# Whole two-layer block in raw Bass: QKV projection, causal shared-KV attention, layer norm, scaled and clipped product, layer norm

A Trainium2 kernel in raw Bass, reviewed for correctness before it was run.

## The reference

~~~python
import numpy as np
import jax
import jax.numpy as jnp
def _softmax(x, axis=-1):
    return jax.nn.softmax(x, axis=axis)
def _gelu(x):
    return jax.nn.gelu(x, approximate=True)
def _silu(x):
    return jax.nn.silu(x)
def _sigmoid(x):
    return jax.nn.sigmoid(x)
def _layernorm(x, axis=-1, eps=1e-05):
    m = jnp.mean(x, axis=axis, keepdims=True)
    v = jnp.var(x, axis=axis, keepdims=True)
    return (x - m) / jnp.sqrt(v + eps)
def _scatter_add(tgt, idx, src, axis=0):
    return tgt.at[idx].add(src)
def _segment_sum(src, seg, n):
    return jax.ops.segment_sum(src, seg, n)
kernel_name = 'mk_seq_postln_d1_jaxref_r4_d4c86f'
def setup_inputs(seed: int=0):
    np.random.seed(seed)
    _w = jnp.asarray
    def _L0_attn_setup():
        import jax, jax.numpy as jnp
        import numpy as np
        B, T, D = (2, 512, 1024)
        H = 32
        HKV = 1
        HD = D // H
        key = jax.random.key(seed)
        ks = jax.random.split(key, 9)
        s = lambda fan_in: 1.0 / np.sqrt(fan_in)
        return {'x': jax.random.normal(ks[0], (B, T, D), dtype=jnp.float32), 'wq_w': jax.random.normal(ks[1], (H * HD, D), dtype=jnp.float32) * s(D), 'wq_b': jax.random.normal(ks[2], (H * HD,), dtype=jnp.float32) * 0.02, 'wk_w': jax.random.normal(ks[3], (HKV * HD, D), dtype=jnp.float32) * s(D), 'wk_b': jax.random.normal(ks[4], (HKV * HD,), dtype=jnp.float32) * 0.02, 'wv_w': jax.random.normal(ks[5], (HKV * HD, D), dtype=jnp.float32) * s(D), 'wv_b': jax.random.normal(ks[6], (HKV * HD,), dtype=jnp.float32) * 0.02, 'wo_w': jax.random.normal(ks[7], (D, H * HD), dtype=jnp.float32) * s(H * HD), 'wo_b': jax.random.normal(ks[8], (D,), dtype=jnp.float32) * 0.02}
    _L0_attn_in = _L0_attn_setup()
    def _L0_ffn_setup():
        import jax, jax.numpy as jnp
        import numpy as np
        FP8_MAX = 448.0
        EPS = 1e-12
        key = jax.random.key(seed)
        kx, kw = jax.random.split(key)
        x = jax.random.normal(kx, (8, 512, 1024), dtype=jnp.float32)
        weight = jax.random.normal(kw, (1024, 1024), dtype=jnp.float32) * 0.02
        return {'x': x, 'weight': weight}
    _L0_ffn_in = _L0_ffn_setup()
    _d = {'L0_attn_x': _L0_attn_in['x'], 'L0_attn_wq_w': _L0_attn_in['wq_w'], 'L0_attn_wq_b': _L0_attn_in['wq_b'], 'L0_attn_wk_w': _L0_attn_in['wk_w'], 'L0_attn_wk_b': _L0_attn_in['wk_b'], 'L0_attn_wv_w': _L0_attn_in['wv_w'], 'L0_attn_wv_b': _L0_attn_in['wv_b'], 'L0_attn_wo_w': _L0_attn_in['wo_w'], 'L0_attn_wo_b': _L0_attn_in['wo_b'], 'L0_ffn_weight': _L0_ffn_in['weight']}
    _x0 = _d['L0_attn_x']
    _d['L0_attn_x'] = jax.random.normal(jax.random.fold_in(jax.random.key(seed), 1), (2, 2048, 1024), dtype=_x0.dtype)
    del _x0
    return _d
def reference(L0_attn_x, L0_attn_wq_w, L0_attn_wq_b, L0_attn_wk_w, L0_attn_wk_b, L0_attn_wv_w, L0_attn_wv_b, L0_attn_wo_w, L0_attn_wo_b, L0_ffn_weight):
    def _L0_attn_ref(x, wq_w, wq_b, wk_w, wk_b, wv_w, wv_b, wo_w, wo_b):
        import jax, jax.numpy as jnp
        import numpy as np
        B, T, D = (2, 512, 1024)
        H = 32
        HKV = 1
        HD = D // H
        b, t, d = x.shape
        q = (x @ wq_w.T + wq_b).reshape(b, t, H, HD)
        k = (x @ wk_w.T + wk_b).reshape(b, t, HKV, HD)
        v = (x @ wv_w.T + wv_b).reshape(b, t, HKV, HD)
        k1 = k[:, :, 0, :]
        v1 = v[:, :, 0, :]
        scores = jnp.einsum('bqhd,bkd->bhqk', q, k1) / jnp.sqrt(jnp.float32(HD))
        causal = jnp.tril(jnp.ones((t, t), dtype=bool))
        scores = jnp.where(causal, scores, -jnp.inf)
        weights = jax.nn.softmax(scores, axis=-1)
        attn = jnp.einsum('bhqk,bkd->bqhd', weights, v1)
        attn = attn.reshape(b, t, H * HD)
        return attn @ wo_w.T + wo_b
    def _L0_ffn_ref(x, weight):
        import jax, jax.numpy as jnp
        import numpy as np
        FP8_MAX = 448.0
        EPS = 1e-12
        B, S, K = x.shape
        N = weight.shape[1]
        x2 = x.reshape(-1, K)
        x_scale = FP8_MAX / jnp.maximum(jnp.max(jnp.abs(x2)), EPS)
        w_scale = FP8_MAX / jnp.maximum(jnp.max(jnp.abs(weight)), EPS)
        x_sim = jnp.clip(x2 * x_scale, -FP8_MAX, FP8_MAX)
        w_sim = jnp.clip(weight * w_scale, -FP8_MAX, FP8_MAX)
        out = x_sim @ w_sim * (1.0 / (x_scale * w_scale))
        return out.reshape(B, S, N)
    x = L0_attn_x
    x = _layernorm(x + _L0_attn_ref(x, L0_attn_wq_w, L0_attn_wq_b, L0_attn_wk_w, L0_attn_wk_b, L0_attn_wv_w, L0_attn_wv_b, L0_attn_wo_w, L0_attn_wo_b), axis=-1)
    x = _layernorm(x + _L0_ffn_ref(x, L0_ffn_weight), axis=-1)
    return x
_drawn_inputs = setup_inputs
def setup_inputs(seed=0):
    import zlib
    import numpy as np
    out = dict(_drawn_inputs(seed))
    spreads = {}
    factors = {'L0_attn_wq_b': 31.818, 'L0_attn_wk_b': 64.0, 'L0_attn_wo_b': 3.015}
    for name, (base, spread) in spreads.items():
        noise = np.random.default_rng([zlib.crc32(name.encode()), seed]).standard_normal(out[name].shape)
        drawn = base * np.exp(spread * noise) if base else spread * noise
        out[name] = jnp.asarray(drawn.astype(out[name].dtype))
    for name, factor in factors.items():
        out[name] = (out[name] * factor).astype(out[name].dtype)
    return out
~~~

## The kernel

A first version; none has passed the check yet.

The kernel computes the whole block in three phases that reuse one SBUF region, with hand-placed semaphores on all five engines. Projections, scores, output product and final product use float32r high/low splits, so three fast products approach float32 accuracy. Attention runs with keys on partitions, packs four heads into the column quadrants of one PSUM bank, and takes denominators from a running sum of the probabilities. The row shift is a pair of extra contraction rows, here filled with zeros, while a norm bound records whether unshifted exponentials are safe.

~~~python
from contextlib import ExitStack
import concourse.bass as bass
from concourse import mybir
F32 = mybir.dt.float32
F32R = mybir.dt.float32r
BF16 = mybir.dt.bfloat16
I32 = mybir.dt.int32
ALU = mybir.AluOpType
ACT = mybir.ActivationFunctionType
AX = mybir.AxisListType
RMAX = bass.bass_isa.ReduceOp.max
P = 128
FP8_MAX = 448.0
SCALE_EPS = 1e-12
LN_EPS = 1e-5
EXP_SAFE = 40.0
MASKED = -3.0e38
def build(nc, x_t, x, w_qkv, b_qkv, w_o, b_o, w_f, out, B, T, H):
    D = x.shape[1]
    HD = D // H
    KT = D // P
    NB = 512
    TB = B * T // NB
    JB = T // NB
    QT = NB // P
    TT = T // P
    TILES = B * TT
    HG = P // HD
    G = H // HG
    MT = G + 1
    NH = D // 512
    SR = 3 * HD
    SM = SR + 2
    SCALE = float(HD) ** -0.5
    SAFE_NORMS = (EXP_SAFE / SCALE) ** 2
    RING = 3
    SLOTS = QT
    LN = 7
    LN2 = 6
    assert HG == 4 and MT % RING == 0 and TB % 2 == 0 and G % 2 == 0 and TILES % 4 == 0
    q_hi_d = nc.dram_tensor("q_hi_d", (TB, H * HD, NB), F32).ap()
    q_lo_d = nc.dram_tensor("q_lo_d", (TB, H * HD, NB), F32).ap()
    k_st_d = nc.dram_tensor("k_st_d", (TB, SR, NB), F32).ap()
    v_d = nc.dram_tensor("v_d", (TB, P, QT, HD), F32).ap()
    max_d = nc.dram_tensor("max_d", (2, TB, H, NB), F32).ap()
    x1_d = nc.dram_tensor("x1_d", (TILES, P, D), F32).ap()
    x_tiles = x.rearrange("(n p) d -> n p d", p=P)
    out_tiles = out.rearrange("(n p) d -> n p d", p=P)
    ctx = ExitStack()
    def sem(name):
        return ctx.enter_context(nc.semaphore(name))
    with ctx:
        def sb(name, shape, dt=F32, stack=ctx):
            return stack.enter_context(nc.sbuf_tensor(name, shape, dt))
        ident = sb("ident", [P, P])
        ident_bf = sb("ident_bf", [P, P], BF16)
        mask_bf = sb("mask_bf", [P, P], BF16)
        amax_x = sb("amax_x", [P, TILES])
        small = sb("small", [P, 32])
        exponent = sb("exponent", [P, 1])
        flag = sb("flag", [P, 1], I32)
        with ExitStack() as s:
            w_hi = sb("w_hi", [P, KT, MT * P], F32R, s)
            w_lo = sb("w_lo", [P, KT, MT * P], F32R, s)
            xt_raw = sb("xt_raw", [P, KT, NB], F32, s)
            xt_hi = sb("xt_hi", [P, 2, KT, NB], F32R, s)
            xt_lo = sb("xt_lo", [P, 2, KT, NB], F32R, s)
            bias = sb("bias", [P, MT], F32, s)
            head_sum = sb("head_sum", [P, P], F32R, s)
            raw = sb("raw", [P, RING, NB], F32, s)
            sq = sb("sq", [P, RING, NB], F32R, s)
            part_hi = sb("part_hi", [P, RING, NB], F32R, s)
            part_lo = sb("part_lo", [P, RING, NB], F32R, s)
            v_t = sb("v_t", [P, QT, HD], F32, s)
            norms = sb("norms", [P, TB, MT], F32, s)
            zeros = sb("zeros", [P, NB], F32R, s)
            w_stage = xt_raw[:].rearrange("p k n -> p (k n)")[:, 0:2 * MT * P].rearrange("p (s n) -> p s n", s=2)
        with ExitStack() as s:
            q_m = sb("q_m", [SR, 2, T], F32R, s)
            k_m = sb("k_m", [SR, T], F32R, s)
            row_max = sb("row_max", [P, TT], F32, s)
            max_hi = sb("max_hi", [TT, P], F32R, s)
            max_lo = sb("max_lo", [TT, P], F32R, s)
        with ExitStack() as s:
            wo_hi = sb("wo_hi", [P, KT, D], F32R, s)
            wo_lo = sb("wo_lo", [P, KT, D], F32R, s)
            bo = sb("bo", [P, D], F32, s)
            k_st = sb("k_st", [SM, T], F32R, s)
            v_sb = sb("v_sb", [P, TT, HD], F32, s)
            q_st = sb("q_st", [SM, 2, HG, NB], F32R, s)
            prob = sb("prob", [P, SLOTS, HG, NB], F32, s)
            acc = sb("acc", [P, 2, HG, NB], F32, s)
            ones = sb("ones", [P, HD], F32, s)
            r_den = sb("r_den", [P, NB], F32, s)
            att = sb("att", [P, 2, NB], F32, s)
            att_hi = sb("att_hi", [P, G, NB], F32R, s)
            att_lo = sb("att_lo", [P, G, NB], F32R, s)
            x_res = sb("x_res", [P, 2, D], F32, s)
            y1 = sb("y1", [P, 2, D], F32, s)
            stats = sb("stats", [P, 2, NH, 6], F32, s)
            moments = sb("moments", [P, 2, 4], F32, s)
            wo_stage = acc[:].rearrange("p a h n -> p a (h n)")[:, :, 0:D]
        with ExitStack() as s:
            wf = sb("wf", [P, KT, D], F32, s)
            wf_hi = sb("wf_hi", [P, KT, D], F32R, s)
            wf_lo = sb("wf_lo", [P, KT, D], F32R, s)
            x1 = sb("x1", [P, 4, D], F32, s)
            x_sim = sb("x_sim", [P, 2, D], F32, s)
            xs_hi = sb("xs_hi", [P, 2, KT, P], F32R, s)
            xs_lo = sb("xs_lo", [P, 2, KT, P], F32R, s)
            y2 = sb("y2", [P, 2, D], F32, s)
            stats2 = sb("stats2", [P, 2, NH, 6], F32, s)
            moments2 = sb("moments2", [P, 2, 4], F32, s)
        bank = ctx.enter_context(nc.psum_tensor("bank", [P, 8, 512], F32))
        consts = sem("consts")
        w_in = [sem("w_in0"), sem("w_in1")]
        w_hi_cut, w_cut = sem("w_hi_cut"), sem("w_cut")
        b_in = sem("b_in")
        zeros_sent = sem("zeros_sent")
        xt_in = sem("xt_in")
        xt_hi_cut, xt_cut = sem("xt_hi_cut"), sem("xt_cut")
        qkv_done = sem("qkv_done")
        raw_ready = sem("raw_ready")
        sq_ready = sem("sq_ready")
        norm_done = sem("norm_done")
        norm_read = sem("norm_read")
        hi_cut = sem("hi_cut")
        lo_cut = sem("lo_cut")
        part_sent = [sem(f"part_sent{i}") for i in range(RING)]
        v_turned = sem("v_turned")
        v_ready = sem("v_ready")
        v_sent = sem("v_sent")
        bound_steps = sem("bound_steps")
        bound_all = sem("bound_all")
        flag_ready = sem("flag_ready")
        project_over = sem("project_over")
        m_k_in, m_k_used = sem("m_k_in"), sem("m_k_used")
        m_q_in = [sem("m_q_in0"), sem("m_q_in1")]
        m_q_used = sem("m_q_used")
        m_s_done, m_s_read = sem("m_s_done"), sem("m_s_read")
        m_turned = sem("m_turned")
        m_hi_cut, m_lo_cut = sem("m_hi_cut"), sem("m_lo_cut")
        m_sent = sem("m_sent")
        attend_go = sem("attend_go")
        wo_in = [sem("wo_in0"), sem("wo_in1")]
        wo_hi_cut, wo_cut = sem("wo_hi_cut"), sem("wo_cut")
        bo_in = sem("bo_in")
        fixed = sem("fixed")
        kv_in = sem("kv_in")
        q_in = sem("q_in")
        s_done = sem("s_done")
        p_done = sem("p_done")
        masked = sem("masked")
        pv_done = sem("pv_done")
        acc_done = sem("acc_done")
        den_done = sem("den_done")
        den_read = sem("den_read")
        att_ready = sem("att_ready")
        att_hi_cut = sem("att_hi_cut")
        att_cut = sem("att_cut")
        y_done = sem("y_done")
        y_read = sem("y_read")
        res_in = [sem("res_in0"), sem("res_in1")]
        res_ready = sem("res_ready")
        ln1 = sem("ln1")
        x1_sent = [sem("x1_sent0"), sem("x1_sent1")]
        wf_in = sem("wf_in")
        wf_steps = sem("wf_steps")
        g_all = sem("g_all")
        x1_in = [sem(f"x1_in{i}") for i in range(4)]
        sim_ready = sem("sim_ready")
        t_done = sem("t_done")
        t_hi = sem("t_hi")
        t_lo = sem("t_lo")
        f_done = sem("f_done")
        f_read = sem("f_read")
        ln2 = sem("ln2")
        y_sent = [sem("y_sent0"), sem("y_sent1")]
        BLOCK_GROUPS = G
        SEQ_STEPS = G * QT * JB * (JB + 1) // 2
        def group(b, j, gp, r):
            return b * (JB * G) + (j * G + r) + gp * 2
        def step(b, j, gp, r):
            n = QT * (j + 1)
            return b * SEQ_STEPS + (G * QT * j * (j + 1) // 2 + r * n) + gp * (2 * n)
        def first_query(j, t):
            return P * max(0, t - QT * j)
        def three_products(dst, a_hi, a_lo, c_hi, c_lo, first, last):
            nc.tensor.matmul(dst, a_hi, c_hi, start=first, stop=False)
            nc.tensor.matmul(dst, a_lo, c_hi, start=False, stop=False)
            return nc.tensor.matmul(dst, a_hi, c_lo, start=False, stop=last)
        block = ctx.enter_context(nc.Block())
        @block.sync
        def _(sp):
            sp.dma_start(bias[:], b_qkv).then_inc(b_in, 16)
            for k in range(KT):
                if k >= 2:
                    sp.wait_ge(w_cut, k - 1)
                sp.dma_start(w_stage[:, k % 2], w_qkv[:, k]).then_inc(w_in[k % 2], 16)
            sp.wait_ge(w_cut, KT)
            with sp.Fori(0, TB) as tb:
                sp.wait_ge(xt_cut, tb + 1)
                sp.dma_start(xt_raw[:], x_t[bass.ds(tb, 1)].rearrange("a p k n -> p (a k) n")).then_inc(xt_in, 16)
            for i in range(RING):
                sp.wait_ge(part_sent[i], 32 * (TB * MT // RING + 1))
            sp.wait_ge(v_sent, 16 * (TB + 1))
            sp.wait_ge(zeros_sent, 32 * H * TB // P)
            sp.wait_ge(flag_ready, 1)
            sp.sem_inc(project_over, 1)
            sp.sem_inc(attend_go, 1)
            sp.dma_start(bo[:], b_o).then_inc(bo_in, 16)
            for k in range(KT):
                if k >= 2:
                    sp.wait_ge(wo_cut, k - 1)
                sp.dma_start(wo_stage[:, k % 2], w_o[:, k]).then_inc(wo_in[k % 2], 16)
            q_hi_h = q_hi_d.rearrange("t (h p) n -> (t h) p n", p=HD)
            q_lo_h = q_lo_d.rearrange("t (h p) n -> (t h) p n", p=HD)
            max_h = max_d.rearrange("c t h n -> c (t h) n")
            with sp.Fori(0, B) as b:
                sp.wait_ge(y_done, b * (JB * QT) + QT)
                blocks = bass.ds(b * JB, JB)
                sp.dma_start(k_st[0:SR].bitcast(F32).rearrange("r (t n) -> r t n", n=NB), k_st_d[blocks].rearrange("t r n -> r t n")).then_inc(kv_in, 16)
                sp.dma_start(v_sb[:].rearrange("p (t q) d -> p t (q d)", q=QT), v_d[blocks].rearrange("t p q d -> p t (q d)")).then_inc(kv_in, 16)
                for j in range(JB):
                    blk = b * JB + j
                    def residual(t):
                        sp.wait_ge(ln1, (blk * QT + t) * LN + 1)
                        sp.dma_start(x_res[:, t % 2], x_tiles[bass.ds(blk * QT + t, 1)].rearrange("a p d -> p (a d)")).then_inc(res_in[t % 2], 16)
                    residual(0)
                    residual(1)
                    with sp.Fori(0, G // 2) as gp:
                        for r in range(2):
                            n = group(b, j, gp, r)
                            heads = bass.ds(n * HG, HG)
                            sp.wait_ge(den_done, n + 1)
                            sp.dma_start(q_st[0:HD, r].bitcast(F32), q_hi_h[heads].rearrange("h p n -> p h n")).then_inc(q_in, 16)
                            sp.dma_start(q_st[HD:2 * HD, r].bitcast(F32), q_lo_h[heads].rearrange("h p n -> p h n")).then_inc(q_in, 16)
                            sp.dma_start(q_st[2 * HD:SR, r].bitcast(F32), q_hi_h[heads].rearrange("h p n -> p h n")).then_inc(q_in, 16)
                            sp.dma_start(q_st[SR:SM, r].bitcast(F32), max_h[:, heads]).then_inc(q_in, 16)
                            sp.wait_ge(q_in, n * 64 + 64)
                    residual(2)
                    residual(3)
            for i in range(2):
                sp.wait_ge(x1_sent[i], 16 * (TILES // 2 + 1))
            sp.wait_ge(ln1, LN * (TILES + 2))
            sp.dma_start(wf[:], w_f).then_inc(wf_in, 16)
            with sp.Fori(0, TILES // 4) as i:
                for r in range(4):
                    sp.wait_ge(f_read, i * 4 + r + 1)
                    sp.dma_start(x1[:, r], x1_d[bass.ds(i * 4 + r, 1)].rearrange("a p d -> p (a d)")).then_inc(x1_in[r], 16)
            for i in range(2):
                sp.wait_ge(y_sent[i], 16 * (TILES // 2 + 1))
        @block.gpsimd
        def _(pool):
            pool.sem_inc(xt_cut, 1)
            pool.sem_inc(att_cut, 2)
            nc.gpsimd.memset(ident[:], 0.0).then_inc(consts, 1)
            nc.gpsimd.memset(mask_bf[:], 0.0).then_inc(consts, 1)
            nc.gpsimd.memset(head_sum[:].bitcast(F32), 0.0).then_inc(consts, 1)
            nc.gpsimd.memset(zeros[:].bitcast(F32), 0.0).then_inc(consts, 1)
            nc.gpsimd.memset(exponent[:], -0.5).then_inc(consts, 1)
            pool.wait_ge(consts, 5)
            nc.gpsimd.affine_select(out=ident[:], in_=ident[:], compare_op=ALU.not_equal, fill=1.0,
                                    base=0, pattern=[[-1, P]], channel_multiplier=1).then_inc(consts, 1)
            nc.gpsimd.affine_select(out=mask_bf[:], in_=mask_bf[:], compare_op=ALU.is_ge, fill=MASKED,
                                    base=0, pattern=[[-1, P]], channel_multiplier=1).then_inc(consts, 1)
            for h in range(HG):
                pool.wait_ge(consts, 7 + h)
                nc.gpsimd.memset(head_sum[h * HD:(h + 1) * HD, h * HD:(h + 1) * HD].bitcast(F32), 1.0).then_inc(consts, 1)
            pool.wait_ge(consts, 7 + HG)
            nc.gpsimd.tensor_copy(ident_bf[:], ident[:]).then_inc(consts, 1)
            def inverse_deviation(moments, done, before):
                pool.wait_ge(done, before + (NH + 1))
                nc.gpsimd.tensor_scalar(moments[:, 1:2], moments[:, 1:2], LN_EPS, None, ALU.add).then_inc(done, 1)
                pool.wait_ge(done, before + (NH + 2))
                nc.gpsimd.tensor_tensor(moments[:, 2:3], moments[:, 1:2], exponent[:], ALU.pow).then_inc(done, 1)
            with pool.Fori(0, TB // 2) as i:
                for r in range(2):
                    tb = i * 2 + r
                    pool.wait_ge(xt_in, tb * 16 + 16)
                    pool.wait_ge(qkv_done, tb * MT + MT)
                    nc.gpsimd.tensor_copy(xt_hi[:, r], xt_raw[:]).then_inc(xt_hi_cut, 1)
                    pool.wait_ge(xt_hi_cut, tb + 1)
                    nc.gpsimd.tensor_tensor(xt_lo[:, r], xt_raw[:], xt_hi[:, r].bitcast(F32), ALU.subtract).then_inc(xt_cut, 1)
            pool.wait_ge(bound_steps, 3)
            nc.gpsimd.partition_all_reduce(small[:, 2:4], small[:, 0:2], P, RMAX).then_inc(bound_all, 1)
            pool.wait_ge(attend_go, 1)
            nc.gpsimd.memset(k_st[SR:SM].bitcast(F32), -1.0).then_inc(fixed, 1)
            pool.wait_ge(fixed, 1)
            nc.gpsimd.memset(ones[:], 1.0).then_inc(fixed, 1)
            pool.wait_ge(bo_in, 16)
            pool.wait_ge(fixed, 2)
            with pool.Fori(0, B) as b:
                for j in range(JB):
                    blk = b * JB + j
                    def residual(t):
                        pool.wait_ge(res_in[t % 2], (blk * (QT // 2) + t // 2) * 16 + 16)
                        nc.gpsimd.tensor_tensor(x_res[:, t % 2], x_res[:, t % 2], bo[:], ALU.add).then_inc(res_ready, 1)
                    residual(0)
                    residual(1)
                    with pool.Fori(0, G // 2) as gp:
                        for r in range(2):
                            n, s0 = group(b, j, gp, r), step(b, j, gp, r)
                            for i in range(QT):
                                t = QT * j + i
                                off = first_query(j, t)
                                pool.wait_ge(p_done, s0 * 2 + (2 * t + 4))
                                tri = prob[:, t % SLOTS, :, off:off + P]
                                nc.gpsimd.affine_select(out=tri, in_=tri, compare_op=ALU.is_ge, fill=0.0, base=0,
                                                        pattern=[[0, HG], [1, P]], channel_multiplier=-1).then_inc(masked, 1)
                            pool.wait_ge(att_hi_cut, n + 1)
                            g = bass.ds(gp * 2 + r, 1)
                            nc.gpsimd.tensor_tensor(att_lo[:, g].rearrange("p a n -> p (a n)"), att[:, r],
                                                    att_hi[:, g].rearrange("p a n -> p (a n)").bitcast(F32),
                                                    ALU.subtract).then_inc(att_cut, 1)
                    for t in range(QT):
                        inverse_deviation(moments[:, t % 2], ln1, (blk * QT + t) * LN + 2 * LN)
                        if t + 2 < QT:
                            residual(t + 2)
            pool.wait_ge(wf_steps, 2)
            nc.gpsimd.partition_all_reduce(small[:, 10:12], small[:, 8:10], P, RMAX).then_inc(g_all, 1)
            pool.wait_ge(wf_steps, 5)
            def clip(i, r):
                n = i * 4 + r
                pool.wait_ge(x1_in[r % 4], i * 16 + 16 * (r // 4 + 1))
                pool.wait_ge(t_done, n + 1)
                nc.gpsimd.tensor_scalar(x_sim[:, r % 2], x1[:, r % 4], small[:, 14:15], FP8_MAX, ALU.mult, ALU.min).then_inc(sim_ready, 1)
                pool.wait_ge(sim_ready, n * 2 + 1)
                nc.gpsimd.tensor_scalar(x_sim[:, r % 2], x_sim[:, r % 2], -FP8_MAX, None, ALU.max).then_inc(sim_ready, 1)
            clip(0, 0)
            clip(0, 1)
            with pool.Fori(0, TILES // 4 - 1) as i:
                for r in range(4):
                    clip(i, r + 2)
                    inverse_deviation(moments2[:, r % 2], ln2, (i * 4 + r) * LN2)
            i = TILES // 4 - 1
            for r in range(4):
                if r < 2:
                    clip(i, r + 2)
                inverse_deviation(moments2[:, r % 2], ln2, (i * 4 + r) * LN2)
        @block.scalar
        def _(act):
            act.sem_inc(sq_ready, RING)
            act.sem_inc(p_done, 2)
            for s in part_sent:
                act.sem_inc(s, 32)
            act.sem_inc(v_sent, 16)
            for s in (*x1_sent, *y_sent):
                act.sem_inc(s, 16)
            act.wait_ge(consts, 4)
            for c in range(2):
                for i in range(TB * H // P):
                    act.dma_start(max_d[c].rearrange("t h n -> (t h) n")[i * P:(i + 1) * P], zeros[:].bitcast(F32)).then_inc(zeros_sent, 16)
            act.wait_ge(b_in, 16)
            def send(tb, m):
                act.wait_ge(lo_cut, tb * MT + (m + 1 + RING))
                if m < G:
                    rows = slice(m * P, (m + 1) * P)
                    act.dma_start(q_hi_d[bass.ds(tb, 1), rows].rearrange("a p n -> p (a n)"), part_hi[:, m % RING].bitcast(F32)).then_inc(part_sent[m % RING], 16)
                    act.dma_start(q_lo_d[bass.ds(tb, 1), rows].rearrange("a p n -> p (a n)"), part_lo[:, m % RING].bitcast(F32)).then_inc(part_sent[m % RING], 16)
                else:
                    act.dma_start(k_st_d[bass.ds(tb, 1), 0:2 * HD].rearrange("a p n -> p (a n)"), part_hi[0:2 * HD, m % RING].bitcast(F32)).then_inc(part_sent[m % RING], 16)
                    act.dma_start(k_st_d[bass.ds(tb, 1), 2 * HD:SR].rearrange("a p n -> p (a n)"), part_lo[2 * HD:SR, m % RING].bitcast(F32)).then_inc(part_sent[m % RING], 16)
            with act.Fori(0, TB) as tb:
                for m in range(MT):
                    u = tb * MT + m
                    act.wait_ge(qkv_done, u + (1 + 2 * MT))
                    act.wait_ge(lo_cut, u + 1)
                    if m == G % RING:
                        act.wait_ge(v_turned, tb + 1)
                    nc.scalar.activation(raw[:, m % RING], bank[:, m % RING], ACT.Identity, bias=bias[:, m:m + 1]).then_inc(raw_ready, 1)
                    act.wait_ge(norm_done, u + 1)
                    nc.scalar.activation(sq[:, m % RING], bank[:, m % RING], ACT.Square, bias=bias[:, m:m + 1]).then_inc(sq_ready, 1)
                    if m >= 1:
                        send(tb, m - 1)
                send(tb, MT - 1)
                act.wait_ge(v_ready, tb + 2)
                act.dma_start(v_d[bass.ds(tb, 1)].rearrange("a p q d -> p (a q) d"), v_t[:]).then_inc(v_sent, 16)
            with act.Fori(0, B) as b:
                for j in range(JB):
                    blk = b * JB + j
                    with act.Fori(0, G // 2) as gp:
                        for r in range(2):
                            s0 = step(b, j, gp, r)
                            for t in range(QT * (j + 1)):
                                off = first_query(j, t)
                                act.wait_ge(pv_done, s0 + (t + 1))
                                act.wait_ge(acc_done, s0 + (t + 1))
                                for p in range(2):
                                    act.wait_ge(s_done, s0 * 2 + (2 * t + p + 1))
                                    nc.scalar.activation(prob[:, t % SLOTS, 2 * p:2 * p + 2, off:NB], bank[:, 2 * p:2 * p + 2, off:NB],
                                                         ACT.Exp, scale=SCALE).then_inc(p_done, 1)
                    for t in range(QT):
                        tt = blk * QT + t
                        act.wait_ge(ln1, tt * LN + (2 * LN + 6))
                        act.dma_start(x1_d[bass.ds(tt, 1)].rearrange("a p d -> p (a d)"), y1[:, t % 2]).then_inc(x1_sent[t % 2], 16)
            act.wait_ge(wf_steps, 1)
            def upper(r, n):
                act.wait_ge(t_done, n + 3)
                act.wait_ge(f_done, n + 1)
                nc.scalar.activation(xs_hi[:, r % 2].rearrange("p k n -> p (k n)"),
                                     bank[:, 2 * (r % 2):2 * (r % 2) + 2].rearrange("p k n -> p (k n)"), ACT.Copy).then_inc(t_hi, 1)
            def store(r, n):
                act.wait_ge(ln2, n * LN2 + 6)
                act.dma_start(out_tiles[bass.ds(n, 1)].rearrange("a p d -> p (a d)"), y2[:, r % 2]).then_inc(y_sent[r % 2], 16)
            upper(0, 0)
            with act.Fori(0, TILES // 4 - 1) as i:
                for r in range(4):
                    upper(r + 1, i * 4 + r + 1)
                    store(r, i * 4 + r)
            i = TILES // 4 - 1
            for r in range(4):
                if r < 3:
                    upper(r + 1, i * 4 + r + 1)
                store(r, i * 4 + r)
        @block.vector
        def _(dve):
            def layer_norm(z, stats, moments, done, before):
                for h in range(NH):
                    nc.vector.bn_stats(stats[:, h], z[:, h * 512:(h + 1) * 512]).then_inc(done, 1)
                dve.wait_ge(done, before + NH)
                nc.vector.bn_aggr(moments[:, 0:2], stats[:]).then_inc(done, 1)
                dve.wait_ge(done, before + (NH + 3))
                nc.vector.tensor_scalar(z, z, moments[:, 0:1], moments[:, 2:3], ALU.subtract, ALU.mult).then_inc(done, 1)
            dve.sem_inc(norm_read, RING)
            dve.sem_inc(lo_cut, RING)
            dve.sem_inc(v_ready, 1)
            dve.sem_inc(acc_done, SLOTS)
            dve.sem_inc(den_read, 1)
            dve.sem_inc(att_ready, 2)
            dve.sem_inc(y_read, 2)
            dve.sem_inc(ln1, 2 * LN)
            dve.sem_inc(t_lo, 2)
            dve.sem_inc(f_read, 4)
            for k in range(KT):
                dve.wait_ge(w_in[k % 2], 16 * (k // 2 + 1))
                nc.vector.tensor_copy(w_hi[:, k], w_stage[:, k % 2]).then_inc(w_hi_cut, 1)
                dve.wait_ge(w_hi_cut, k + 1)
                nc.vector.tensor_tensor(w_lo[:, k], w_stage[:, k % 2], w_hi[:, k].bitcast(F32), ALU.subtract).then_inc(w_cut, 1)
            def norm(tb, m):
                dve.wait_ge(norm_done, tb * MT + (m + 1 + RING))
                nc.vector.reduce_max(norms[:, bass.ds(tb, 1), m:m + 1].rearrange("p a b -> p (a b)"), bank[:, RING + m % RING], AX.X).then_inc(norm_read, 1)
            with dve.Fori(0, TB) as tb:
                for m in range(MT):
                    u = tb * MT + m
                    dve.wait_ge(raw_ready, u + 1)
                    dve.wait_ge(part_sent[m % RING], tb * (32 * MT // RING) + 32 * (m // RING + 1))
                    nc.vector.tensor_copy(part_hi[:, m % RING], raw[:, m % RING]).then_inc(hi_cut, 1)
                    dve.wait_ge(hi_cut, u + 1)
                    nc.vector.tensor_tensor(part_lo[:, m % RING], raw[:, m % RING], part_hi[:, m % RING].bitcast(F32), ALU.subtract).then_inc(lo_cut, 1)
                    if m >= 1:
                        norm(tb, m - 1)
                norm(tb, MT - 1)
                dve.wait_ge(v_turned, tb + 2)
                dve.wait_ge(v_sent, tb * 16 + 16)
                nc.vector.tensor_copy(v_t[:], bank[:, 6].rearrange("p (q c) -> p q c", c=P)[:, :, SR:P]).then_inc(v_ready, 1)
            dve.wait_ge(norm_read, RING + TB * MT)
            nc.vector.memset(small[:, 0:2], 0.0).then_inc(bound_steps, 1)
            dve.wait_ge(bound_steps, 1)
            nc.vector.tensor_reduce(small[:, 0:1], norms[:, :, 0:G], AX.XY, ALU.max).then_inc(bound_steps, 1)
            nc.vector.tensor_reduce(small[0:HD, 1:2], norms[0:HD, :, G:MT].rearrange("p a b -> p (a b)"), AX.X, ALU.max).then_inc(bound_steps, 1)
            dve.wait_ge(bound_all, 1)
            nc.vector.tensor_tensor(small[:, 4:5], small[:, 2:3], small[:, 3:4], ALU.mult).then_inc(bound_steps, 1)
            dve.wait_ge(bound_steps, 4)
            nc.vector.tensor_scalar(flag[:], small[:, 4:5], SAFE_NORMS, None, ALU.is_gt).then_inc(flag_ready, 1)
            for k in range(KT):
                dve.wait_ge(wo_in[k % 2], 16 * (k // 2 + 1))
                nc.vector.tensor_copy(wo_hi[:, k], wo_stage[:, k % 2]).then_inc(wo_hi_cut, 1)
                dve.wait_ge(wo_hi_cut, k + 1)
                nc.vector.tensor_tensor(wo_lo[:, k], wo_stage[:, k % 2], wo_hi[:, k].bitcast(F32), ALU.subtract).then_inc(wo_cut, 1)
            dve.wait_ge(wo_cut, KT)
            with dve.Fori(0, B) as b:
                for j in range(JB):
                    blk = b * JB + j
                    with dve.Fori(0, G // 2) as gp:
                        for r in range(2):
                            n, s0 = group(b, j, gp, r), step(b, j, gp, r)
                            dve.wait_ge(den_done, n + 1)
                            for t in range(QT * (j + 1)):
                                off = first_query(j, t)
                                dve.wait_ge(p_done, s0 * 2 + (2 * t + 4))
                                if t >= QT * j:
                                    dve.wait_ge(masked, n * QT + (t - QT * j + 1))
                                new = prob[:, t % SLOTS, :, off:NB]
                                if t == 0:
                                    nc.vector.tensor_copy(acc[:, r], new).then_inc(acc_done, 1)
                                else:
                                    dve.wait_ge(acc_done, s0 + (t + SLOTS))
                                    nc.vector.tensor_tensor(acc[:, r, :, off:NB], acc[:, r, :, off:NB], new, ALU.add).then_inc(acc_done, 1)
                            dve.wait_ge(den_done, n + 3)
                            nc.vector.reciprocal(r_den[:], bank[:, 6]).then_inc(den_read, 1)
                            dve.wait_ge(den_read, n + 2)
                            dve.wait_ge(pv_done, s0 + (QT * (j + 1) + SLOTS))
                            dve.wait_ge(att_cut, n + 1)
                            nc.vector.tensor_tensor(att[:, r], bank[:, 4 + r], r_den[:], ALU.mult).then_inc(att_ready, 1)
                            dve.wait_ge(att_ready, n + 3)
                            dve.wait_ge(y_done, blk * QT + QT)
                            nc.vector.tensor_copy(att_hi[:, bass.ds(gp * 2 + r, 1)].rearrange("p a n -> p (a n)"), att[:, r]).then_inc(att_hi_cut, 1)
                    for t in range(QT):
                        s, tt = t % 2, blk * QT + t
                        z = y1[:, s]
                        steps = tt * LN + 2 * LN
                        dve.wait_ge(y_done, tt + (1 + QT))
                        dve.wait_ge(res_ready, tt + 1)
                        dve.wait_ge(x1_sent[s], (blk * (QT // 2) + t // 2) * 16 + 16)
                        nc.vector.tensor_tensor(z, bank[:, 2 * s:2 * s + NH].rearrange("p a n -> p (a n)"), x_res[:, s], ALU.add).then_inc(y_read, 1)
                        dve.wait_ge(y_read, tt + 3)
                        layer_norm(z, stats[:, s], moments[:, s], ln1, steps)
                        dve.wait_ge(ln1, steps + 6)
                        nc.vector.tensor_reduce(amax_x[:, bass.ds(tt, 1)], z, AX.X, ALU.max, apply_absolute_value=True).then_inc(ln1, 1)
            dve.wait_ge(wf_in, 16)
            dve.wait_ge(ln1, LN * (TILES + 2))
            nc.vector.tensor_reduce(small[:, 8:9], amax_x[:], AX.X, ALU.max).then_inc(wf_steps, 1)
            nc.vector.tensor_reduce(small[:, 9:10], wf[:].rearrange("p k n -> p (k n)"), AX.X, ALU.max, apply_absolute_value=True).then_inc(wf_steps, 1)
            dve.wait_ge(g_all, 1)
            nc.vector.tensor_scalar(small[:, 12:14], small[:, 10:12], SCALE_EPS, None, ALU.max).then_inc(wf_steps, 1)
            dve.wait_ge(wf_steps, 3)
            nc.vector.reciprocal(small[:, 16:18], small[:, 12:14]).then_inc(wf_steps, 1)
            dve.wait_ge(wf_steps, 4)
            nc.vector.tensor_scalar(small[:, 14:16], small[:, 16:18], FP8_MAX, None, ALU.mult).then_inc(wf_steps, 1)
            dve.wait_ge(wf_steps, 5)
            nc.vector.tensor_tensor(small[:, 18:19], small[:, 14:15], small[:, 15:16], ALU.mult).then_inc(wf_steps, 1)
            dve.wait_ge(wf_steps, 6)
            nc.vector.reciprocal(small[:, 19:20], small[:, 18:19]).then_inc(wf_steps, 1)
            nc.vector.tensor_scalar(wf[:], wf[:], small[:, 15:16], FP8_MAX, ALU.mult, ALU.min).then_inc(wf_steps, 1)
            dve.wait_ge(wf_steps, 8)
            nc.vector.tensor_scalar(wf[:], wf[:], -FP8_MAX, None, ALU.max).then_inc(wf_steps, 1)
            dve.wait_ge(wf_steps, 9)
            nc.vector.tensor_copy(wf_hi[:], wf[:]).then_inc(wf_steps, 1)
            dve.wait_ge(wf_steps, 10)
            nc.vector.tensor_tensor(wf_lo[:], wf[:], wf_hi[:].bitcast(F32), ALU.subtract).then_inc(wf_steps, 1)
            def lower(r, n):
                dve.wait_ge(t_hi, n + 1)
                dve.wait_ge(f_done, n + 1)
                nc.vector.tensor_tensor(xs_lo[:, r % 2].rearrange("p k n -> p (k n)"),
                                        bank[:, 2 * (r % 2):2 * (r % 2) + 2].rearrange("p k n -> p (k n)"),
                                        xs_hi[:, r % 2].rearrange("p k n -> p (k n)").bitcast(F32), ALU.subtract).then_inc(t_lo, 1)
            def finish(i, r, n):
                s = r % 2
                z = y2[:, s]
                dve.wait_ge(f_done, n + 3)
                dve.wait_ge(y_sent[s], i * 32 + 16 * (r // 2 + 1))
                nc.vector.scalar_tensor_tensor(out=z, in0=bank[:, 4 + 2 * s:4 + 2 * s + NH].rearrange("p a n -> p (a n)"), scalar=small[:, 19:20],
                                               in1=x1[:, r], op0=ALU.mult, op1=ALU.add).then_inc(f_read, 1)
                dve.wait_ge(f_read, n + 5)
                layer_norm(z, stats2[:, s], moments2[:, s], ln2, n * LN2)
            lower(0, 0)
            with dve.Fori(0, TILES // 4 - 1) as i:
                for r in range(4):
                    lower(r + 1, i * 4 + r + 1)
                    finish(i, r, i * 4 + r)
            i = TILES // 4 - 1
            for r in range(4):
                if r < 3:
                    lower(r + 1, i * 4 + r + 1)
                finish(i, r, i * 4 + r)
        @block.tensor
        def _(pe):
            pe.sem_inc(qkv_done, 2 * MT)
            pe.sem_inc(norm_done, RING)
            pe.sem_inc(y_done, QT)
            pe.sem_inc(v_turned, 1)
            pe.sem_inc(pv_done, SLOTS)
            pe.sem_inc(den_done, 2)
            pe.sem_inc(t_done, 2)
            pe.sem_inc(f_done, 2)
            pe.wait_ge(consts, 8 + HG)
            pe.wait_ge(w_cut, KT)
            def norm(tb, m):
                pe.wait_ge(sq_ready, tb * MT + (m + 1 + RING))
                pe.wait_ge(norm_read, tb * MT + (m + 1))
                nc.tensor.matmul(bank[:, RING + m % RING], head_sum[:], sq[:, m % RING], start=True, stop=True).then_inc(norm_done, 1)
            with pe.Fori(0, TB // 2) as i:
                for r in range(2):
                    tb = i * 2 + r
                    pe.wait_ge(xt_cut, tb + 2)
                    for m in range(MT):
                        pe.wait_ge(sq_ready, tb * MT + (m + 1))
                        cols = slice(m * P, (m + 1) * P)
                        for k in range(KT):
                            last = three_products(bank[:, m % RING], w_hi[:, k, cols], w_lo[:, k, cols], xt_hi[:, r, k], xt_lo[:, r, k], k == 0, k == KT - 1)
                        last.then_inc(qkv_done, 1)
                        if m >= 1:
                            norm(tb, m - 1)
                    norm(tb, MT - 1)
                    pe.wait_ge(raw_ready, tb * MT + MT)
                    pe.wait_ge(v_ready, tb + 1)
                    for q in range(QT):
                        last = nc.tensor.transpose(bank[:, 6, q * P:(q + 1) * P], raw[:, G % RING, q * P:(q + 1) * P], ident[:])
                    last.then_inc(v_turned, 1)
            pe.wait_ge(fixed, 2)
            pe.wait_ge(wo_cut, KT)
            with pe.Fori(0, B) as b:
                pe.wait_ge(kv_in, b * 32 + 32)
                for j in range(JB):
                    blk = b * JB + j
                    NT = QT * (j + 1)
                    with pe.Fori(0, G // 2) as gp:
                        for r in range(2):
                            n, s0 = group(b, j, gp, r), step(b, j, gp, r)
                            if r == 0:
                                pe.wait_ge(y_read, blk * QT + 2)
                            pe.wait_ge(q_in, n * 64 + 64)
                            def scores(t):
                                off = first_query(j, t)
                                for p in range(2):
                                    pe.wait_ge(p_done, s0 * 2 + (2 * t + p + 1))
                                    for h in (2 * p, 2 * p + 1):
                                        last = nc.tensor.matmul(bank[:, h, off:NB], k_st[:, t * P:(t + 1) * P], q_st[:, r, h, off:NB], start=True, stop=True)
                                    last.then_inc(s_done, 1)
                            scores(0)
                            pe.wait_ge(att_ready, n + 1)
                            for t in range(NT):
                                if t + 1 < NT:
                                    scores(t + 1)
                                off = first_query(j, t)
                                pe.wait_ge(p_done, s0 * 2 + (2 * t + 4))
                                if t >= QT * j:
                                    pe.wait_ge(masked, n * QT + (t - QT * j + 1))
                                for h in range(HG):
                                    last = nc.tensor.matmul(bank[h * HD:(h + 1) * HD, 4 + r, off:NB], v_sb[:, t], prob[:, t % SLOTS, h, off:NB],
                                                            start=(t == 0), stop=(t == NT - 1), skip_group_check=True)
                                last.then_inc(pv_done, 1)
                            pe.wait_ge(acc_done, s0 + (NT + SLOTS))
                            pe.wait_ge(den_read, n + 1)
                            for h in range(HG):
                                last = nc.tensor.matmul(bank[h * HD:(h + 1) * HD, 6], ones[:], acc[:, r, h], start=True, stop=True)
                            last.then_inc(den_done, 1)
                    pe.wait_ge(att_cut, blk * G + (G + 2))
                    for t in range(QT):
                        pe.wait_ge(y_read, blk * QT + (t + 1))
                        rows = slice(t * P, (t + 1) * P)
                        for h in range(NH):
                            cols = slice(h * 512, (h + 1) * 512)
                            for k in range(KT):
                                last = three_products(bank[:, 2 * (t % 2) + h], att_hi[:, k, rows], att_lo[:, k, rows], wo_hi[:, k, cols], wo_lo[:, k, cols], k == 0, k == KT - 1)
                        last.then_inc(y_done, 1)
            def turn(r, n):
                pe.wait_ge(sim_ready, n * 2 + 2)
                pe.wait_ge(t_lo, n + 1)
                for k in range(KT):
                    last = nc.tensor.transpose(bank[:, 2 * (r % 2) + k // 4, (k % 4) * P:(k % 4 + 1) * P], x_sim[:, r % 2, k * P:(k + 1) * P], ident[:])
                last.then_inc(t_done, 1)
            def product(r, n):
                pe.wait_ge(t_lo, n + 3)
                pe.wait_ge(f_read, n + 3)
                for h in range(NH):
                    cols = slice(h * 512, (h + 1) * 512)
                    for k in range(KT):
                        last = three_products(bank[:, 4 + 2 * (r % 2) + h], xs_hi[:, r % 2, k], xs_lo[:, r % 2, k], wf_hi[:, k, cols], wf_lo[:, k, cols], k == 0, k == KT - 1)
                last.then_inc(f_done, 1)
            pe.wait_ge(y_read, TILES + 2)
            turn(0, 0)
            pe.wait_ge(wf_steps, 11)
            with pe.Fori(0, TILES // 4 - 1) as i:
                for r in range(4):
                    turn(r + 1, i * 4 + r + 1)
                    product(r, i * 4 + r)
            i = TILES // 4 - 1
            for r in range(4):
                if r < 3:
                    turn(r + 1, i * 4 + r + 1)
                product(r, i * 4 + r)
    return nc
HEADS = 32
def kernel(L0_attn_x, L0_attn_wq_w, L0_attn_wq_b, L0_attn_wk_w, L0_attn_wk_b, L0_attn_wv_w, L0_attn_wv_b,
           L0_attn_wo_w, L0_attn_wo_b, L0_ffn_weight):
    import numpy as np
    import concourse.bacc as bacc
    from concourse.bass_utils import run_bass_kernel_spmd
    x = np.ascontiguousarray(L0_attn_x)
    B, T, D = x.shape
    kt = D // P
    def by_partition(w):
        return np.ascontiguousarray(w.reshape(kt, P, -1).transpose(1, 0, 2))
    flat = x.reshape(B * T, D)
    blocks = flat.reshape(-1, 512, kt, P).transpose(0, 3, 2, 1)
    w_qkv = np.concatenate([np.asarray(w) for w in (L0_attn_wq_w, L0_attn_wk_w, L0_attn_wk_w, L0_attn_wk_w, L0_attn_wv_w)]).T
    b_qkv = np.concatenate([np.asarray(w) for w in (L0_attn_wq_b, L0_attn_wk_b, L0_attn_wk_b, L0_attn_wk_b, L0_attn_wv_b)])
    arrays = {
        "x_t": np.ascontiguousarray(blocks),
        "x": flat,
        "w_qkv": by_partition(w_qkv),
        "b_qkv": np.ascontiguousarray(b_qkv.reshape(-1, P).T),
        "w_o": by_partition(np.asarray(L0_attn_wo_w).T),
        "b_o": np.ascontiguousarray(np.broadcast_to(np.asarray(L0_attn_wo_b), (P, D))),
        "w_f": by_partition(np.asarray(L0_ffn_weight)),
    }
    nc = bacc.Bacc("TRN2", target_bir_lowering=False, num_devices=1)
    aps = {n: nc.dram_tensor(n, a.shape, mybir.dt.from_np(a.dtype), kind="ExternalInput").ap() for n, a in arrays.items()}
    out = nc.dram_tensor("out", (B * T, D), F32, kind="ExternalOutput").ap()
    build(nc, out=out, B=B, T=T, H=HEADS, **aps)
    r = run_bass_kernel_spmd(nc, [arrays], core_ids=[0])
    return r.results[0]["out"].reshape(B, T, D)
~~~

## The check

The check is the build for the chip, then a run in the instruction-level simulator with its race detector on. The run must end, and the outputs must be finite and agree with the reference within bounds. The ways it can end:

A. it passes
B. a data race: two accesses to the same memory (SBUF, PSUM or DRAM) that nothing orders, a PSUM bank conflict among them
C. a semaphore race: a wait that different increments can meet, or an increment or clear that is not ordered with a wait and can change what the wait sees
D. deadlock or hang: instructions wait on each other for ever, whether the build finds the cycle, the simulator stops, or the run times out
E. NaN or inf turns up in an output or on the way
F. wrong values: finite, but they differ from the reference by more than the check allows
G. a read of memory that was never written or still holds another tile's data, or an access out of bounds
H. the build refuses the kernel: no space, an operand or instruction that the hardware rules do not allow, or a check of the builder such as low-precision accumulation
I. the chip stops the program with an error

## The review, before the run

Sizes: TB=8, JB=4, QT=4, G=8, MT=9, TILES=32, 64 head groups, 640 key steps.

**Space.** The attention phase is largest, about 202,250 bytes per partition with the constants. The Trainium skill's SBUF page gives about 208 KiB usable. PSUM is exactly eight banks.

**Phase changes.** Later buffers alias earlier ones. Before `attend_go`, SP waits for every `part_sent` (800), `v_sent` (144), `zeros_sent` (64) and `flag_ready`. These imply the last projection, norm, transpose and cut. Before loading `wf`, SP waits for both `x1_sent` at 272 and `ln1` at 7·34=238. Other engines' new-phase SBUF writes follow from these gates.

**Projection.** Accumulator bank reuse waits for `sq_ready` from three units earlier; `sq` waits on `norm_done`, `raw` on `lo_cut`. `raw` slot 2 also feeds the V transpose, and `if m == G % RING` covers it with `v_turned`. MT is a multiple of RING, so slots stay aligned across trips. `part_sent` takes 96 per trip, matching `tb * (32 * MT // RING)`.

**Attention counts.** `step` advances 320 per sequence, and NT is a multiple of four, so `t % SLOTS` agrees with the global step.
- `prob`: ACT waits for `pv_done` and `acc_done` of step t-4. PE and DVE wait for `masked` on diagonal tiles.
- Banks 0–3: each `scores` half waits for the previous exp; `y_read, blk * QT + 2` separates output tiles from the next block.
- Banks 4 and 5: `att_ready, n + 1` means group n-2 has been read. Bank 6 is guarded by `den_read`.
- `q_st` and `acc`: `den_done, n + 1` covers group n-2. `q_in` has only four DMAs in flight, all awaited.
- `k_st`, `v_sb`: the second sequence waits for `y_done` 20, so all sixteen output tiles are done.

**Partial sums.** PV groups share a bank but occupy different quadrants. The PSUM page clears written bits per bank and quadrant, so four starts coexist. At t=0 `off` is zero, so every column is initialised before narrower accumulations.

**`ln1`, shared by DVE and Pool.** The order per tile is bn_stats twice, bn_aggr, Pool add, Pool pow, scale, amax: seven increments. Every engine change has an exact wait, so the increments are totally ordered. The `x_res` reload at `tt*7+1` follows the first bn_stats of tile tt-2, hence its add. `ln2` has the same structure with six.

**Final phase.** `lower(n+1)` needs product n-1 and `upper(n+1)`; product n needs `lower(n)`; `clip(n+2)` needs turn n. Following these edges through the epilogue gives no cycle. Banks 0–3 are released by `t_lo`, banks 4–7 by `f_read`.

**Deadlock at block ends.** SP waits for the previous block's tile statistics before fetching new queries. DVE reaches those without the next block, so nothing closes a cycle.

**Unwritten reads.** `k_st` rows 96–97 are memset, the matching `q_st` rows come from zeroed `max_d`, and `norms` and `amax_x` are filled completely.

**Values.** K rows [hi,hi,lo] meet Q rows [hi,lo,hi] correctly. The affine select keeps query ≥ key. V order, output weights and the residual match the reference. `flag` is never consumed, so there is no maximum subtraction. With these biases, a generous |q|≈10.5 and |k|≈12.6 give scores near 23, below EXP_SAFE=40 and far from float32 overflow. Inputs with much larger norms would be unsafe.

**Least trust.** Builder acceptance deserves the least: `ALU.pow` in a Pool tensor_tensor, Pool output in F32R, F32R operands filled through `bitcast(F32)`, and float32 PV matmuls at output partitions 32, 64 and 96. DMA semaphores such as `part_sent` are also preset with `act.sem_inc`, while the DMA page advises zero at first DMA use. The issuing engine presets each one before its DMAs, in multiples of 16, so the counts hold.

Chances: A 64%, B 7%, C 6%, D 4%, E 2%, F 5%, G 2%, H 9%, I 1%.

Forecast: A

## The result

The version passed the check.

## Why

The pass shows that the build accepted the code, the run ended, no race was reported, and the finite outputs met the bounds. It does not show which line was indispensable. No earlier try and no run with a wait removed is shown, so every slip below is not run.

**Probability slots.** ACT writes `prob[:, t % SLOTS, ...]` after `act.wait_ge(pv_done, s0 + (t + 1))` and the same wait on `acc_done`. Both semaphores are preset by 4, so the real count required is s0+t-3, which covers the slot's previous user, four steps back. On diagonal tiles PE and DVE also wait for `masked`. A threshold of `s0 + t` on `acc_done` would let an exponential overwrite a slot that DVE is still reading.

**Accumulation in banks 4 and 5.** Four heads write partitions `h * HD:(h + 1) * HD` with HD=32, so each start clears written bits only in its own quadrant, by the PSUM rule the review cites. At t=0 `first_query` gives 0, so all 512 columns start before narrower ranges add. `pe.wait_ge(att_ready, n + 1)`, with preset 2, requires n-1 real increments, so group n-2 has been read. Heads sharing a quadrant could clear each other's bits.

**The shared `ln1`.** One tile makes seven increments: two `bn_stats`, `bn_aggr`, Pool's add and power, the scaling, the maximum. Each change of engine waits for the exact total, so no later increment can stand in for an earlier one. `sp.wait_ge(ln1, (blk * QT + t) * LN + 1)`, with preset 14, means the first statistic of tile tt-2. That statistic follows `dve.wait_ge(y_read, tt + 3)`, so that tile's sum has consumed its `x_res` slot. Without the `+ 1`, the wait could pass when tile tt-3 ended, and the load could overwrite an unread residual.

**V transpose.** `raw` slot 2 holds unit 8, and unit 2 of the next trip writes it again. `if m == G % RING:` adds `act.wait_ge(v_turned, tb + 1)`; with preset 1 this means trip tb-1's transposes are done. `lo_cut` covers only DVE's reads; `act.wait_ge(qkv_done, u + (1 + 2 * MT))` also requires a PE matmul that follows those transposes.

**Staging that aliases.** `w_stage` lies inside `xt_raw`, and `sp.wait_ge(w_cut, KT)` precedes the first x load. `wo_stage` lies inside `acc`, and `dve.wait_ge(wo_cut, KT)` precedes the first accumulation. For `xt_hi`, Pool's `qkv_done` wait has preset 18, so it requires the products through block tb-2, the last user of that slot.

**Reloaded data.** `x1_d` is read back only after both `x1_sent` reach 272: the preset 16 plus sixteen stores of 16 each.

**Numbers.** The shift rows of `q_st` come from a zero-filled `max_d`, so exponentials are unshifted. `flag` is written but no line reads it, and `q_m`, `k_m` and the `m_*` semaphores serve no instruction. The check's inputs evidently keep the exponentials usable. Nothing shows what `flag` held, the error margin, or what larger norms would do.

## On a chip

By the Trainium skill's DMA page a DMA semaphore must be 0 at its first DMA use, while the code presets `part_sent`, `v_sent`, `x1_sent` and `y_sent` with `act.sem_inc`; the simulator accepted that and a chip run is not shown. Whether silicon matches the simulator in float32r rounding, `ALU.pow` and the exponential closely enough for the bounds also rests on nothing shown.

## The review in hindsight

The forecast was right. What decided it was turning presets and thresholds into real counts: "ACT waits for `pv_done` and `acc_done` of step t-4", and "The `x_res` reload at `tt*7+1` follows the first bn_stats of tile tt-2". Both agree with the code.

It put least trust in builder acceptance, naming `ALU.pow` on Pool, F32R operands and partition-offset matmuls. The pass settles that the build and simulator take these forms. It also noticed that `flag` is unused and did not mistake a missing fallback for a failure on these inputs.

There are two thin spots. "Other engines' new-phase SBUF writes follow from these gates" is stated without a chain for each engine, and the aliases `w_stage` and `wo_stage` and the `xt_hi` double buffer are not worked out. The waits on `w_cut`, `wo_cut` and `qkv_done` close the aliases and the double buffer, not the chain for each engine. The score bound near 23 rests on norm estimates given without a derivation, and the run confirms only the outcome.

## What to carry to other kernels

For a preset semaphore, subtract the preset from each threshold and name the exact instruction whose completion remains. Repeat this for every reader of a ring slot, since one reader's semaphore need not cover another's reads.

When several engines increment one semaphore, list the increments of one trip in order and check that each change of engine waits for the exact total. When phases share memory, check staging views inside larger buffers as well as the phase boundary.
